# A change to a kernel

A Trainium2 kernel in raw Bass. Each change is traced through the code before it is run; then its result is given, and at the end why.

## The inputs

From the reference program:

~~~python
kernel_name = 'mk_gnn_ffn_d1_gnn_r32_0107b0'
~~~

The reference program's inputs, by name, type and shape:

~~~text
x: float32 [625, 256]
src: int32 [20000]
dst: int32 [20000]
L0_gnn_W0: float32 [512, 256]
L0_gnn_b0: float32 [256]
L0_gnn_W1: float32 [512, 256]
L0_gnn_b1: float32 [256]
L0_gnn_W2: float32 [512, 256]
L0_gnn_b2: float32 [256]
L0_gnn_Wf: float32 [1024, 256]
L0_gnn_bf: float32 [256]
L0_ffn_Wg: float32 [256, 8]
L0_ffn_bg: float32 [8]
L0_ffn_W1: float32 [8, 256, 512]
L0_ffn_b1: float32 [8, 512]
L0_ffn_W2: float32 [8, 512, 256]
L0_ffn_b2: float32 [8, 256]
~~~

## The kernel

This version passes the check below. Parts that the changes do not touch are left out, as marked.

~~~python
import concourse.bass as bass
from concourse import mybir
from contextlib import ExitStack
import numpy as np
NODES = 625
EDGES = 20000
D = 256
LEVELS = 3
EXPERTS = 8
HID = 512
EPS = 1e-5
P = 128
NT = -(-NODES // P)
NPAD = NT * P
USED = NODES + NODES % 2
LAST = NODES - (NT - 1) * P
EVEN = LAST // 16 * 16
KC = D // P
HC = HID // P
EP = 125
ET = EDGES // EP
EH = 2
EQ = ET // EH
assert EP * ET == EDGES and EQ * EH == ET and EQ <= P
CT = 4
UNITS = ET // CT
UNROLL = 8
RING = 4
TURNS = UNITS // UNROLL
PANES = 4
TURN_W = (9, 10, 13, 17, 19)
CHUNKS = UNROLL + 2 * (UNITS - UNROLL)
KSLOT = NT * max(TURN_W) * CT
SPLIT = 3 * P
SPLIT_CHUNK = UNROLL + 2 * (UNITS - 2 * UNROLL)
def chunks_of(u):
    if u < UNROLL:
        return [(u, 0, CT)]
    k = UNROLL + 2 * (u - UNROLL)
    return [(k, 0, CT // 2), (k + 1, CT // 2, CT // 2)]
def chunks_before(u):
    return chunks_of(u)[0][0] if u < UNITS else CHUNKS
def turn_of_chunk(k):
    return 0 if k < UNROLL else 1 + (k - UNROLL) // (2 * UNROLL)
WD = 36
GRING = 2
AW = NPAD + WD
MAX_PASSES = -(-NODES // WD)
KEY = 1024
assert 2 * CT * EP < 4096
assert GRING * NT * WD * CT <= RING * KSLOT
WARM_GATE, WARM_ROUTE, WARM_GATHER = 6, 40, 28
ROUND = float(2 ** 30)
NOT_PICKED = 4096.0
MAX_TILES = (2 * NODES + EXPERTS * (P - 1)) // P
SLOT_TILES = MAX_TILES + 1
SPARE = NODES
FIXED = (2 * NODES + EXPERTS * P // 2) // P
AHEAD = 5
assert AHEAD < FIXED < MAX_TILES and FIXED % 4 == 1 and SPARE + P <= NPAD + P
def build(nc, x, src, dst, W, B, Wf, bf, Wg, bg, W1, b1, W2, b2, out):
    f32, f32r = mybir.dt.float32, mybir.dt.float32r
    bf16, i32, i16, u32 = mybir.dt.bfloat16, mybir.dt.int32, mybir.dt.int16, mybir.dt.uint32
    ALU = mybir.AluOpType
    ACT = mybir.ActivationFunctionType
    AX = mybir.AxisListType
    ds = bass.ds
    ctx = ExitStack()
    with ctx:
        def sb(name, shape, dt, scope=ctx):
            return scope.enter_context(nc.sbuf_tensor(name, shape, dt))
        def sem(name):
            return ctx.enter_context(nc.semaphore(name))
        w1_sb = sb("w1_sb", [P, EXPERTS, KC, HID], f32)
        w2_sb = sb("w2_sb", [P, EXPERTS, HC, D], f32)
        wg_sb = sb("wg_sb", [P, KC, EXPERTS], f32)
        bg_bc = sb("bg_bc", [P, EXPERTS], f32)
        x_sb = sb("x_sb", [P, NT, D], f32)
        x1_sb = sb("x1_sb", [P, NT, D], f32)
        ident = sb("ident", [P, P], f32)
        ones_sq = sb("ones_sq", [P, P], f32r)
        ones_bf = sb("ones_bf", [P, P], bf16)
        tri_bf = sb("tri_bf", [P, P], bf16)
        stats = sb("stats", [P, NT, 6], f32)
        mv = sb("mv", [P, NT, 2], f32)
        std = sb("std", [P, NT], f32)
        rstd = sb("rstd", [P, NT], f32)
        var_eps = sb("var_eps", [P, NT], f32)
        newton = sb("newton", [P, NT], f32)
        shift = sb("shift", [P, NT], f32)
        iota_lo = sb("iota_lo", [P, P, CT], i16)
        x2_rows = nc.dram_tensor("x2_rows", (NPAD + P, D), f32, kind="Internal").ap()
        iota_pos = sb("iota_pos", [P, P, 2 * NT], bf16)
        count_lo = sb("count_lo", [P, P], i16)
        count_key = sb("count_key", [P, NT, max(TURN_W)], i16)
        gnn = ExitStack()
        z0 = sb("z0", [P, KC, NPAD], f32, gnn)
        ht_hi = sb("ht_hi", [P, KC, NPAD], f32r, gnn)
        ht_lo = sb("ht_lo", [P, KC, NPAD], f32r, gnn)
        hot_lo = sb("hot_lo", [EP, RING, P, CT], bf16, gnn)
        hot_key = sb("hot_key", [EP, RING * KSLOT], bf16, gnn)
        key_tables = sb("key_tables", [P, NT * sum(TURN_W) * CT], i16, gnn)
        diag = sb("diag", [P, NT, P], f32, gnn)
        w_stage = sb("w_stage", [P, 3, KC, D], f32, gnn)
        w_hi = sb("w_hi", [P, 2, KC, 3 * D], f32r, gnn)
        w_lo = sb("w_lo", [P, 2, KC, 3 * D], f32r, gnn)
        b_level = sb("b_level", [P, LEVELS - 1, D], f32, gnn)
        b0_col = sb("b0_col", [P, KC], f32, gnn)
        a_f = sb("a_f", [P, NT, AW], f32, gnn)
        a_hi = sb("a_hi", [P, NT, AW], f32r, gnn)
        cnt_f = sb("cnt_f", [P, NPAD], f32, gnn)
        deg_col = sb("deg_col", [P, NT], f32, gnn)
        rdeg_col = sb("rdeg_col", [P, NT], f32, gnn)
        ys_f = sb("ys_f", [P, NT, D], f32, gnn)
        ut_hi = sb("ut_hi", [P, KC, NPAD], f32r, gnn)
        ut_lo = sb("ut_lo", [P, KC, NPAD], f32r, gnn)
        ys_hi = sb("ys_hi", [P, NT, D], f32r, gnn)
        ys_lo = sb("ys_lo", [P, NT, D], f32r, gnn)
        xn = x1_sb
        src_nat = sb("src_nat", [EQ, EH, EP], i32, gnn)
        dst_nat = sb("dst_nat", [EQ, EH, EP], i32, gnn)
        hi_nat = sb("hi_nat", [EQ, EH, EP], i32, gnn)
        lo_nat = sb("lo_nat", [EQ, EH, EP], i32, gnn)
        edge_nat = sb("edge_nat", [EQ, 2, EH, EP], f32, gnn)
        edge_key = sb("edge_key", [EP, ET], f32, gnn)
        edge_rel = sb("edge_rel", [EP, 2, ET], i16, gnn)
        span = sb("span", [EQ, 2], f32, gnn)
        span_diag = sb("span_diag", [EQ, 2, EQ], f32, gnn)
        span_bc = sb("span_bc", [P, 2, CHUNKS], f32, gnn)
        base_i = sb("base_i", [1, CHUNKS], i32, gnn)
        limit = sb("limit", [1, CHUNKS], f32, gnn)
        base_floor = sb("base_floor", [1, CHUNKS], f32, gnn)
        over = sb("over", [1, CHUNKS], f32, gnn)
        flags = sb("flags", [1, 2 * CHUNKS], f32, gnn)
        meta = sb("meta", [1, 1], f32, gnn)
        meta_i = sb("meta_i", [1, 1], i32, gnn)
        edge_turn = sb("edge_turn", [EP, 2, UNROLL * CT], i16, gnn)
        steps = sb("steps", [1, MAX_PASSES], f32, gnn)
        passes_i = sb("passes_i", [1, 1], i32, gnn)
        gnn.close()
        ffn = ExitStack()
        b1_bc = sb("b1_bc", [P, EXPERTS, HID], f32, ffn)
        b2_bc = sb("b2_bc", [P, EXPERTS, D], f32, ffn)
        xc_t = sb("xc_t", [P, KC, NPAD], f32, ffn)
        mean_sum = sb("mean_sum", [P, NT, EXPERTS], f32, ffn)
        score = sb("score", [P, NT, EXPERTS], f32, ffn)
        best = sb("best", [P, NT, 8], f32, ffn)
        best_id = sb("best_id", [P, NT, 8], u32, ffn)
        iota_e = sb("iota_e", [P, NT, EXPERTS], f32, ffn)
        pick = sb("pick", [P, 2, NT, EXPERTS], f32, ffn)
        both_bf = sb("both_bf", [P, NT, EXPERTS], bf16, ffn)
        std_sum = sb("std_sum", [P, NT], f32, ffn)
        rstd_half = sb("rstd_half", [P, NT], f32, ffn)
        bias_std = sb("bias_std", [P, NT, EXPERTS], f32, ffn)
        not_picked = sb("not_picked", [P, NT, EXPERTS], f32, ffn)
        slots_up = sb("slots_up", [P, EXPERTS], f32, ffn)
        slot_end = sb("slot_end", [P, EXPERTS + 1], f32, ffn)
        round_off = sb("round_off", [P, EXPERTS], f32, ffn)
        slot = sb("slot", [P, NT, EXPERTS], f32, ffn)
        slot_pick = sb("slot_pick", [P, 2, NT, EXPERTS], f32, ffn)
        slot_1 = sb("slot_1", [P, 2, NT], f32, ffn)
        slot_i = sb("slot_i", [P, 2, NT], i32, ffn)
        tile_pos_i = sb("tile_pos_i", [P, 2, 2, NT], i32, ffn)
        tile_pos = sb("tile_pos", [P, 2, 2, NT], bf16, ffn)
        place_0 = sb("place_0", [P, NT], f32, ffn)
        place_1 = sb("place_1", [P, NT], f32, ffn)
        from_1 = sb("from_1", [P, 2, NT], f32, ffn)
        in_1 = sb("in_1", [P, 2, NT], f32, ffn)
        in_tile = sb("in_tile", [P, 2, SLOT_TILES, NT], bf16, ffn)
        tile_start = sb("tile_start", [1, SLOT_TILES], f32, ffn)
        tile_no = sb("tile_no", [P, SLOT_TILES], bf16, ffn)
        row_part = sb("row_part", [P, 2, NT], bf16, ffn)
        hot_place = sb("hot_place", [P, P, 2 * NT], bf16, ffn)
        row_in_tile = sb("row_in_tile", [P, 2, 2, SLOT_TILES, NT], bf16, ffn)
        spare_row = sb("spare_row", [P, 1], f32, ffn)
        unused = sb("unused", [P, SLOT_TILES], f32, ffn)
        row_high = sb("row_high", [P, SLOT_TILES], f32, ffn)
        row_1 = sb("row_1", [P, SLOT_TILES], f32, ffn)
        row_of = sb("row_of", [P, SLOT_TILES], i32, ffn)
        past = sb("past", [1, SLOT_TILES, EXPERTS], f32, ffn)
        owner = sb("owner", [1, SLOT_TILES + 1], f32, ffn)
        owner_i = sb("owner_i", [1, SLOT_TILES + 1], i32, ffn)
        iota_p = sb("iota_p", [P, P], f32, ffn)
        hot_slot = sb("hot_slot", [P, 2, NT, P], f32, ffn)
        x2_f = sb("x2_f", [P, NT, D], f32, ffn)
        xg = sb("xg", [P, FIXED, D], f32, ffn)
        row_get = sb("row_get", [P, 1], i32, ffn)
        xt = sb("xt", [P, KC, 2 * P], f32, ffn)
        h_pre = sb("h_pre", [P, 2, HID], f32, ffn)
        h_act = sb("h_act", [P, 2, HID], f32, ffn)
        h_t = sb("h_t", [P, HC, P], f32, ffn)
        warm = sb("warm", [P, NT], f32, ffn)
        y_sb = sb("y_sb", [P, 4, D], f32, ffn)
        ffn.close()
        bank = [ctx.enter_context(nc.psum_tensor(f"bank{i}", [P, 512], f32)) for i in range(2)]
        cnt_ps = ctx.enter_context(nc.psum_tensor("cnt_ps", [P, 1024], f32))
        bank += [cnt_ps[:, 0:512], cnt_ps[:, 512:1024]]
        bank += [ctx.enter_context(nc.psum_tensor("bank4", [P, 512], f32))]
        g_ps = [ctx.enter_context(nc.psum_tensor(f"g_ps{i}", [P, 512], f32)) for i in range(3)]
        def g_tile(t):
            return g_ps[t // 2][:, (t % 2) * D:(t % 2) * D + D]
        dst_in = sem("dst_in")
        src_in = sem("src_in")
        flagged = sem("flagged")
        x_in = sem("x_in")
        small_in = sem("small_in")
        w_in = [sem(f"w_in{l}") for l in range(LEVELS + 1)]
        ffn_w_in = sem("ffn_w_in")
        b1_in = sem("b1_in")
        b2_in = sem("b2_in")
        consts = sem("consts")
        x_zeroed = sem("x_zeroed")
        pool_chain = sem("pool_chain")
        w_split = sem("w_split")
        bf_added = sem("bf_added")
        u_zeroed = sem("u_zeroed")
        ffn_consts = sem("ffn_consts")
        vec = sem("vec")
        edge_lo_done = sem("edge_lo_done")
        edge_hi_done = sem("edge_hi_done")
        pos_ready = sem("pos_ready")
        edge_nat_done = sem("edge_nat_done")
        span_ready = sem("span_ready")
        span_ps = sem("span_ps")
        span_read = sem("span_read")
        max_read = sem("max_read")
        edge_t_done = sem("edge_t_done")
        edge_col_done = sem("edge_col_done")
        edge_key_done = sem("edge_key_done")
        tables = sem("tables")
        base_ready = sem("base_ready")
        a_zeroed = sem("a_zeroed")
        w_diffed = sem("w_diffed")
        w_hi_done = sem("w_hi_done")
        w1_diffed = sem("w1_diffed")
        w1_hi_done = sem("w1_hi_done")
        hot_made = sem("hot_made")
        pane_done = sem("pane_done")
        gen_ready = sem("gen_ready")
        gen_zeroed = sem("gen_zeroed")
        gen_base = sem("gen_base")
        gen_turn = sem("gen_turn")
        gen_step = sem("gen_step")
        gen_hot = sem("gen_hot")
        gen_free = sem("gen_free")
        gen_done = sem("gen_done")
        gen_written = sem("gen_written")
        gen_moved = sem("gen_moved")
        gen_complete = sem("gen_complete")
        pass_begun = sem("pass_begun")
        var_ready = sem("var_ready")
        std_ready = sem("std_ready")
        rstd_ready = sem("rstd_ready")
# ... lines 254 to 290 left out
        get_taken = sem("get_taken")
        x_got = [sem(f"x_got{b}") for b in range(FIXED)]
        x_t_done = sem("x_t_done")
        scattered = sem("scattered")
        xt_ready = sem("xt_ready")
        up_done = sem("up_done")
# ... lines 297 to 311 left out
        HALVES = [(0, 3 * P), (3 * P, NPAD)]
        Z_OUT = [(h, c) for h in range(2) for c in range(KC)]
        def part(i):
            (h, c) = Z_OUT[i]
            return slice(HALVES[h][0], min(HALVES[h][1], USED)), c
        def xn_bank(i):
            (a, b) = HALVES[Z_OUT[i][0]]
            return (bank[2], bank[3], bank[4], g_ps[0])[i][:, 0:b - a]
        def z_bank(i):
            cols, _ = part(i)
            return bank[i][:, 0:cols.stop - cols.start]
        def z0_bank(i):
            cols, _ = part(i)
            return (bank[2], bank[3], bank[0], bank[1])[i][:, 0:cols.stop - cols.start]
        def cnt_bank(h):
            (a, b) = HALVES[h]
            return g_ps[h][:, 0:b - a]
        def own0_bank(i):
            cols, _ = part(i)
            return (g_ps[0], bank[4])[i % 2][:, 0:cols.stop - cols.start]
        def ys_bank(l, t):
            return bank[(4, 2, 3, 2, 3)[t] if l == 0 else (4, 2, 3)[t % 3]][:, 0:D]
        COLS = [slice(0, SPLIT), slice(SPLIT, NPAD)]
        def gather_ps(h):
            return (bank[0], g_ps[1])[h][:, 0:D].rearrange("p (k s) -> p k s", k=KC)
        def rest_of_tiles(eng, least=0):
            return eng.value_load(owner_i[0:1, SLOT_TILES:SLOT_TILES + 1], min_val=least, max_val=MAX_TILES - FIXED)
        def experts_of(kind, a, b):
            _, ids = nc.values_load_multi_w_load_instructions(
                owner_i[0:1, a:b], engines=(kind,), min_val=0, max_val=EXPERTS - 1,
                skip_runtime_bounds_check_because="a count of at most EXPERTS, cut to EXPERTS - 1 just above")
            return ids
        def xc_bank(t):
            return (bank[0], bank[1], g_ps[0], g_ps[1], bank[0])[t][:, 0:D]
        def up_bank(s):
            return (bank[1], g_ps[0])[s % 2]
        def expert_of(eng, s):
            return eng.value_load(owner_i[0:1, ds(s, 1)], min_val=0, max_val=EXPERTS - 1)
        def pane(k):
            return (bank[0], bank[1], g_ps[1], g_ps[2])[k % PANES][:, 0:NT * TURN_W[turn_of_chunk(k)]]
        def hot_keys(u, n=1):
            w, r = TURN_W[u // UNROLL], u % RING
            slots = hot_key[:].rearrange("p (r f) -> p r f", r=RING)
            return slots[:, r:r + n, 0:NT * w * CT].rearrange("p r (w i) -> p r w i", i=CT)
        def turn_keys(g):
            o = NT * sum(TURN_W[:g]) * CT
            return key_tables[:, o:o + NT * TURN_W[g] * CT].rearrange("p (n w i) -> p n w i", n=NT, i=CT)
        iota_key = key_tables[:, 0:NT * WD * CT].rearrange("p (f i) -> p f i", i=CT)
        gen_span = diag[:, 0:2, 0:UNITS]
        gen_width, gen_base_i = over[:, 0:UNITS], base_i[:, 0:UNITS]
        needed, widest, passes = flags[:, 0:MAX_PASSES], flags[:, CHUNKS:CHUNKS + 1], meta[:]
        def gen_keys():
            return hot_key[:, 0:GRING * NT * WD * CT].rearrange("p (r w i) -> p r w i", r=GRING, i=CT)
        def gen_pane(c):
            return bank[c % 2][:, 0:NT * WD].rearrange("p (n w) -> p n w", n=NT)
        def pass_count(eng):
            return eng.value_load(passes_i[0:1, 0:1], min_val=1, max_val=MAX_PASSES)
        def general(eng):
            return eng.value_load(meta_i[0:1, 0:1], min_val=0, max_val=1)
        def gen_start(eng, c):
            return eng.value_load(gen_base_i[0:1, ds(c, 1)], min_val=0, max_val=NPAD)
        def edge_cols(a):
            return bank[3 + a][0:EP, 0:ET].rearrange("p (j q) -> p q j", j=EH)
        def span_cols(a):
            return (bank[2], g_ps[0])[a][:, 0:EQ]
        @block.sync
        def _(sp):
            def load_weights(l):
                if l < LEVELS:
                    sp.dma_start(w_stage[:, 0:2, :, :],
                                 W[l].rearrange("(h k p) d -> p h k d", h=2, k=KC)).then_inc(w_in[l], 16)
                sp.dma_start(w_stage[:, 2, :, :],
                             Wf[l * D:(l + 1) * D, :].rearrange("(k p) d -> p k d", k=KC)).then_inc(w_in[l], 16)
            sp.dma_start(dst_nat[:], dst.rearrange("(q j e) -> q j e", j=EH, e=EP)).then_inc(dst_in, 16)
            sp.dma_start(src_nat[:], src.rearrange("(q j e) -> q j e", j=EH, e=EP)).then_inc(src_in, 16)
            sp.wait_ge(x_zeroed, 1)
            sp.dma_start(x_sb[:, 0:NT - 1, :], x_rows).then_inc(x_in, 16)
            sp.dma_start(x_sb[0:EVEN, NT - 1, :], x[(NT - 1) * P:(NT - 1) * P + EVEN, :]).then_inc(x_in, 16)
            sp.dma_start(x_sb[EVEN:LAST, NT - 1, :], x[(NT - 1) * P + EVEN:NODES, :]).then_inc(x_in, 16)
            load_weights(0)
            for l in range(1, LEVELS):
                sp.dma_start(b_level[:, l - 1, :], B[l].partition_broadcast(P)).then_inc(small_in, 16)
            sp.dma_start(b0_col[:], B[0].rearrange("(k p) -> p k", k=KC), allow_slow_non_contiguous=True)\
                .then_inc(b0_in, 16)
            sp.dma_start(wg_sb[:], Wg.rearrange("(k p) e -> p k e", k=KC)).then_inc(ffn_w_in, 16)
            sp.dma_start(bg_bc[:], bg.partition_broadcast(P)).then_inc(ffn_w_in, 16)
            for e in range(EXPERTS):
                sp.dma_start(w1_sb[:, e, :, :], W1[e].rearrange("(k p) h -> p k h", k=KC)).then_inc(ffn_w_in, 16)
                sp.dma_start(w2_sb[:, e, :, :], W2[e].rearrange("(k p) d -> p k d", k=HC)).then_inc(ffn_w_in, 16)
            for l in range(1, LEVELS + 1):
                sp.wait_ge(w_split, l + 1)
                load_weights(l)
                if l == 2:
                    sp.wait_ge(g_added, 1)
                    sp.wait_ge(ut_ready, 4)
                    sp.wait_ge(consts, 9)
                    for e in range(EXPERTS):
                        sp.dma_start(b1_bc[:, e, :], b1[e].partition_broadcast(P)).then_inc(b1_in, 16)
                    sp.dma_start(b2_bc[:], b2.rearrange("e d -> (e d)").partition_broadcast(P)
                                 .rearrange("p (e d) -> p e d", e=EXPERTS)).then_inc(b2_in, 16)
            sp.wait_ge(x1_ready, NT)
            sp.dma_start(out[0:(NT - 1) * P, :].rearrange("(t p) d -> p t d", p=P), x1_sb[:, 0:NT - 1, :])\
                .then_inc(x1_stored, 16)
            sp.dma_start(out[(NT - 1) * P:(NT - 1) * P + EVEN, :], x1_sb[0:EVEN, NT - 1, :]).then_inc(x1_stored, 16)
            sp.dma_start(out[(NT - 1) * P + EVEN:NODES, :], x1_sb[EVEN:LAST, NT - 1, :]).then_inc(x1_stored, 16)
            sp.dma_start(out[SPARE:, :], x1_sb[:, 0, :]).then_inc(x1_stored, 16)
            sp.wait_ge(x2_f_done, NT)
            sp.dma_start(x2_rows[0:NPAD, :].rearrange("(t p) d -> p t d", p=P), x2_f[:]).then_inc(x2_stored, 16)
            sp.dma_start(x2_rows[NPAD:, :], x2_f[:, 0, :]).then_inc(x2_stored, 16)
            sp.wait_ge(experts_ready, 1)
            rest = rest_of_tiles(sp)
            sp.wait_ge(scattered, rest * 16 + FIXED * 16)
            sp.sem_inc(all_scattered, 1)
        @block.gpsimd
        def _(pool):
            n = [0]
            def chain(ins):
                n[0] += 1
                ins.then_inc(pool_chain, 1)
                pool.wait_ge(pool_chain, n[0])
            pool.memset(x_sb[:, NT - 1, :], 0.0).then_inc(x_zeroed, 1)
            chain(pool.memset(ident[:], 0.0))
            pool.affine_select(out=ident[:], in_=ident[:], compare_op=ALU.not_equal, fill=1.0, base=0,
                               pattern=[[-1, P]], channel_multiplier=1).then_inc(consts, 1)
            pool.iota(count_lo[:], pattern=[[1, P]], base=0, channel_multiplier=0,
                      allow_small_or_imprecise_dtypes=True).then_inc(consts, 1)
            pool.iota(count_key[:], pattern=[[KEY, NT], [1, max(TURN_W)]], base=0, channel_multiplier=0,
                      allow_small_or_imprecise_dtypes=True).then_inc(consts, 1)
            pool.memset(ones_sq[:].bitcast(f32), 1.0).then_inc(consts, 1)
            pool.memset(base_floor[:, 0:SPLIT_CHUNK], 0.0)
            pool.memset(base_floor[:, SPLIT_CHUNK:], float(SPLIT))
            for g, w in enumerate(TURN_W):
                last = pool.memset(limit[:, chunks_before(g * UNROLL):chunks_before((g + 1) * UNROLL)], float(w))
            last.then_inc(consts, 1)
            pool.memset(ones_bf[:], 1.0).then_inc(consts, 1)
            pool.iota(steps[:], pattern=[[WD, MAX_PASSES]], base=0, channel_multiplier=0,
                      allow_small_or_imprecise_dtypes=True).then_inc(consts, 1)
            pool.wait_ge(edge_hi_done, 1)
            pool.memset(a_f[:], 0.0).then_inc(a_zeroed, 1)
            chain(pool.memset(tri_bf[:], 0.0))
            pool.affine_select(out=tri_bf[:], in_=tri_bf[:], compare_op=ALU.is_ge, fill=1.0, base=0,
                               pattern=[[-1, P]], channel_multiplier=1).then_inc(consts, 1)
            pool.memset(ut_hi[:, :, USED:].bitcast(f32), 0.0).then_inc(u_zeroed, 1)
            pool.memset(ut_lo[:, :, USED:].bitcast(f32), 0.0).then_inc(u_zeroed, 1)
            def split_weights(l):
                r = l % 2
                pool.wait_ge(w_in[l], 32 if l < LEVELS else 16)
                if l >= 2:
                    pool.wait_ge(z_done, 4 * (l - 1))
                    pool.wait_ge(g_added, l - 1)
                parts = [(2, w_stage[:, 2, :, :])]
                if l < LEVELS:
                    chain(pool.tensor_tensor(w_stage[:, 0, :, :], w_stage[:, 0, :, :], w_stage[:, 1, :, :], ALU.subtract))
                    parts = [(0, w_stage[:, 1, :, :]), (1, w_stage[:, 0, :, :]), (2, w_stage[:, 2, :, :])]
                for i, part in parts:
                    pool.tensor_copy(w_hi[:, r, :, i * D:(i + 1) * D], part).then_inc(pool_chain, 1)
                    n[0] += 1
                pool.wait_ge(pool_chain, n[0])
                for i, part in parts:
                    pool.tensor_tensor(w_lo[:, r, :, i * D:(i + 1) * D], part,
                                       w_hi[:, r, :, i * D:(i + 1) * D].bitcast(f32), ALU.subtract)\
                        .then_inc(pool_chain, 1)
                    n[0] += 1
                pool.wait_ge(pool_chain, n[0])
                pool.sem_inc(w_split, 1)
            pool.wait_ge(span_read, 2)
            pool.wait_ge(max_read, 2)
            pool.wait_ge(consts, 5)
            lo, hi = span_bc[0:1, 0, :], span_bc[0:1, 1, :]
            chain(pool.tensor_tensor(over[:], hi, limit[:], ALU.subtract))
            chain(pool.tensor_tensor(flags[:, 0:CHUNKS], over[:], lo, ALU.subtract))
            chain(pool.tensor_tensor(flags[:, CHUNKS:2 * CHUNKS - 2], hi[:, 0:CHUNKS - 2], lo[:, 2:], ALU.subtract))
            pool.tensor_scalar(flags[:, 2 * CHUNKS - 2:], lo[:, SPLIT_CHUNK:SPLIT_CHUNK + 2], -1.0,
                               float(SPLIT - 1), ALU.mult, ALU.add).then_inc(flagged, 1)
            pool.wait_ge(xn_ready, NT)
            pool.dma_start(x_sb[:], bf.unsqueeze(0).unsqueeze(0).broadcast_to((P, NT, D)), accum_op=ALU.add)\
                .then_inc(bf_added, 16)
            pool.wait_ge(a_added, 2 * NT)
            pool.wait_ge(w_in[1], 32)
            pool.tensor_tensor(w_stage[:, 0, :, :], w_stage[:, 0, :, :], w_stage[:, 1, :, :], ALU.subtract)\
                .then_inc(w1_diffed, 1)
            for i, n_hi in ((0, 1), (1, 3), (2, 3)):
                pool.wait_ge(w1_hi_done, n_hi)
                if i == 1:
                    pool.wait_ge(w1_diffed, 1)
                last = pool.tensor_tensor(w_lo[:, 1, :, i * D:(i + 1) * D], w_stage[:, (1, 0, 2)[i], :, :],
                                          w_hi[:, 1, :, i * D:(i + 1) * D].bitcast(f32), ALU.subtract)
            last.then_inc(w_split, 1)
            pool.iota(iota_key.rearrange("p (n w) i -> p n w i", n=NT),
                      pattern=[[KEY, NT], [1, WD], [0, CT]], base=0, channel_multiplier=0,
                      allow_small_or_imprecise_dtypes=True).then_inc(consts, 1)
            split_weights(2)
            pool.iota(iota_pos[:], pattern=[[1, P], [0, 2 * NT]], base=0, channel_multiplier=0,
                      allow_small_or_imprecise_dtypes=True).then_inc(pos_ready, 1)
            split_weights(3)
            pool.wait_ge(x1_ready, NT)
            small = dict(allow_small_or_imprecise_dtypes=True)
            pool.iota(iota_e[:], pattern=[[0, NT], [1, EXPERTS]], base=0, channel_multiplier=0, **small)\
                .then_inc(ffn_consts, 1)
            pool.memset(round_off[:], -ROUND).then_inc(ffn_consts, 1)
            pool.memset(slot_end[:], 0.0).then_inc(ffn_consts, 1)
            pool.wait_ge(ffn_consts, 3)
            pool.affine_select(out=iota_e[:], in_=iota_e[:], compare_op=ALU.is_ge, fill=-1.0, base=NODES - 1,
                               pattern=[[-P, NT], [0, EXPERTS]], channel_multiplier=-1).then_inc(ffn_consts, 1)
            pool.iota(iota_p[:], pattern=[[1, P]], base=1, channel_multiplier=0, **small).then_inc(ffn_consts, 1)
            pool.iota(tile_start[:], pattern=[[P, SLOT_TILES]], base=0, channel_multiplier=0, **small)\
                .then_inc(ffn_consts, 1)
            pool.iota(tile_no[:], pattern=[[1, SLOT_TILES]], base=1, channel_multiplier=0, **small).then_inc(ffn_consts, 1)
            pool.iota(row_part[:, 0, :], pattern=[[1, NT]], base=0, channel_multiplier=0, **small).then_inc(ffn_consts, 1)
            pool.iota(row_part[:, 1, :], pattern=[[0, NT]], base=1, channel_multiplier=1, **small).then_inc(ffn_consts, 1)
            pool.iota(spare_row[:], pattern=[[0, 1]], base=SPARE + 1, channel_multiplier=1, **small).then_inc(ffn_consts, 1)
            pool.wait_ge(rows_ready, 1)
            pool.wait_ge(x2_stored, 32)
            def gather(b, rows):
                pool.indirect_dma_start(
                    out=xg[:, b, :], out_offset=None, in_=x2_rows,
                    in_offset=bass.IndirectOffsetOnAxis(ap=rows, axis=0)).then_inc(x_got[b], 16)
            def scatter(b, rows):
                pool.indirect_dma_start(
                    out=out, out_offset=bass.IndirectOffsetOnAxis(ap=rows, axis=0),
                    in_=y_sb[:, b, :], in_offset=None, compute_op=ALU.add).then_inc(scattered, 16)
            for s in range(2, AHEAD):
                gather(s, row_of[:, s:s + 1])
            pool.wait_ge(x1_stored, 64)
            for s in range(FIXED):
                if s:
                    pool.wait_ge(scattered, s * 16)
                pool.wait_ge(y_ready, s + 1)
                scatter(s % 4, row_of[:, s:s + 1])
                if AHEAD + s < FIXED:
                    gather(AHEAD + s, row_of[:, AHEAD + s:AHEAD + s + 1])
            with pool.If(rest_of_tiles(pool) > 0):
                with pool.Fori(0, rest_of_tiles(pool, 1)) as i:
                    s = i + FIXED
                    pool.wait_ge(y_ready, s)
                    pool.tensor_copy(row_get[:], row_of[:, ds(s, 1)]).then_inc(get_taken, 1)
                    pool.wait_ge(get_taken, i + 1)
                    pool.wait_ge(scattered, s * 16)
                    pool.sem_inc(pool_turn, 1)
                    gather(0, row_get[:])
                    pool.wait_ge(y_ready, s + 1)
                    pool.sem_inc(pool_turn, 1)
                    scatter(0, row_get[:])
        @block.scalar
        def _(act):
            act.wait_ge(consts, 1)
            act.activation(std[:], ident[:, 0:NT], ACT.Sqrt)
            act.activation(a_hi[:, 2:, :], ident[:, 0:1].unsqueeze(2).broadcast_to((P, NT - 2, AW)), ACT.Copy,
                           scale=0.0).then_inc(a_zeroed, 1)
            def key_table(g):
                w = TURN_W[g]
                act.copy(turn_keys(g), count_key[:, :, 0:w].unsqueeze(3).broadcast_to((P, NT, w, CT)))\
                    .then_inc(tables, 1)
            act.wait_ge(consts, 2)
            act.copy(iota_lo[:], count_lo[:].unsqueeze(2).broadcast_to((P, P, CT))).then_inc(tables, 1)
            act.wait_ge(edge_lo_done, 1)
            act.copy(edge_nat[:, 0, :, :], lo_nat[:]).then_inc(edge_nat_done, 1)
            act.wait_ge(consts, 3)
            key_table(0)
            act.wait_ge(edge_t_done, 1)
            act.copy(edge_rel[:, 0, :].rearrange("p (q j) -> p q j", j=EH), edge_cols(0)).then_inc(edge_col_done, 1)
            key_table(1)
            act.wait_ge(a_zeroed, 3)
            act.wait_ge(base_ready, 1)
            def chunk_starts(a):
                _, starts = nc.values_load_multi_w_load_instructions(
                    base_i[0:1, a:a + 8], engines=(mybir.EngineType.Activation,), min_val=0, max_val=NODES - 1,
                    skip_runtime_bounds_check_because="the least of a chunk's node numbers, which are below NODES")
                return starts
            def write_pair(g, a, starts):
                for k in (a, a + 1):
                    act.wait_ge(pane_done, k + 1)
                    if k >= 2:
                        act.wait_ge(a_written, k - 1)
                    act.copy((a_hi, a_f)[k % 2][:, :, ds(starts[k - a], TURN_W[g])],
                             pane(k).rearrange("p (n w) -> p n w", n=NT)).then_inc(a_written, 1)
            def write_chunks(g, a, b):
                for a in range(a, b, 8):
                    starts = chunk_starts(a)
                    for k in range(a, a + 8, 2):
                        write_pair(g, k, starts[k - a:k - a + 2])
            def xn_row(t):
                act.activation(xn[:, t, :], x_sb[:, t, :], ACT.Identity, bias=shift[:, t:t + 1], scale=rstd[:, t:t + 1])\
                    .then_inc(xn_ready, 1)
            def w_upper(i):
                act.copy(w_hi[:, 0, :, i * D:(i + 1) * D], w_stage[:, (1, 0, 2)[i], :, :]).then_inc(w_hi_done, 1)
            def ht_upper(i):
                (h, c) = Z_OUT[i]
                act.wait_ge(xn_t_done, i + 1)
                a, b = HALVES[h]
                act.copy(ht_hi[:, c, a:b], xn_bank(i)).then_inc(ht_hi_done, 1)
            def own0_out(i):
                cols, c = part(i)
                act.wait_ge(own0_ps, i + 1)
                act.activation(z0[:, c, cols], own0_bank(i), ACT.Identity, bias=b0_col[:, c:c + 1])\
                    .then_inc(own0_ready, 1)
            def ys_upper(l, t):
                if l:
                    act.wait_ge(ys_f_ready, (l - 1) * NT + t + 1)
                    act.copy(ys_hi[:, t, :], ys_f[:, t, :]).then_inc(ys_hi_done, 1)
                    return
                act.wait_ge(ys_done, t + 1)
                act.copy(ys_hi[:, t, :], ys_bank(l, t)).then_inc(ys_hi_done, 1)
            starts = chunk_starts(0)
            write_pair(0, 0, starts[0:2])
            write_pair(0, 2, starts[2:4])
            act.wait_ge(var_ready, 1)
            act.activation(std[:], var_eps[:], ACT.Sqrt).then_inc(std_ready, 1)
            write_pair(0, 4, starts[4:6])
            key_table(2)
            write_pair(0, 6, starts[6:8])
            act.wait_ge(edge_col_done, 3)
            act.copy(edge_key[:].rearrange("p (q j) -> p q j", j=EH), edge_cols(1)).then_inc(edge_key_done, 1)
            act.wait_ge(w_in[0], 32)
            w_upper(0)
            starts = chunk_starts(8)
            write_pair(1, 8, starts[0:2])
            act.wait_ge(rstd_ready, 1)
            xn_row(0)
            write_pair(1, 10, starts[2:4])
            xn_row(1)
            write_pair(1, 12, starts[4:6])
            xn_row(2)
            write_pair(1, 14, starts[6:8])
            starts = chunk_starts(16)
            act.wait_ge(w_diffed, 1)
            w_upper(1)
            write_pair(1, 16, starts[0:2])
            xn_row(3)
            write_pair(1, 18, starts[2:4])
            xn_row(4)
            ht_upper(0)
            write_pair(1, 20, starts[4:6])
            ht_upper(1)
            write_pair(1, 22, starts[6:8])
            starts = chunk_starts(24)
            key_table(3)
            write_pair(2, 24, starts[0:2])
            write_pair(2, 26, starts[2:4])
            ht_upper(2)
            ht_upper(3)
            write_pair(2, 28, starts[4:6])
            w_upper(2)
            write_pair(2, 30, starts[6:8])
            key_table(4)
            def write_units(g, u):
                starts = chunk_starts(chunks_before(u))
                for j in range(2):
                    write_pair(g, chunks_before(u) + 2 * j, starts[2 * j:2 * j + 2])
                return starts[4:]
            def write_rest(g, u, starts):
                for j in range(2):
                    write_pair(g, chunks_before(u) + 2 * j, starts[2 * j:2 * j + 2])
            rest = write_units(2, 20)
            ys_upper(0, 0)
            write_rest(2, 22, rest)
            ys_upper(0, 1)
            act.wait_ge(b0_in, 16)
            rest = write_units(3, 24)
            ys_upper(0, 2)
            write_rest(3, 26, rest)
            own0_out(0)
            rest = write_units(3, 28)
            ys_upper(0, 3)
            write_rest(3, 30, rest)
            own0_out(1)
            rest = write_units(4, 32)
            ys_upper(0, 4)
            write_rest(4, 34, rest)
            own0_out(2)
            rest = write_units(4, 36)
            write_rest(4, 38, rest)
            own0_out(3)
            def w1_upper(i):
                act.copy(w_hi[:, 1, :, i * D:(i + 1) * D], w_stage[:, (1, 0, 2)[i], :, :]).then_inc(w1_hi_done, 1)
            act.wait_ge(w_in[1], 32)
            w1_upper(0)
            w1_upper(2)
            def gen_write_turn(turn, g):
                for c in range(UNROLL):
                    start = gen_start(act, g * UNROLL + c)
                    act.wait_ge(gen_written, turn * UNROLL + (c + 2))
                    act.wait_ge(gen_done, turn * UNROLL + (c + 1))
                    act.copy(a_f[:, :, ds(start, WD)], gen_pane(c)).then_inc(gen_written, 1)
            act.wait_ge(meta_ready, 1)
            with act.If(general(act) > 0):
                act.sem_inc(gen_written, 2)
                act.wait_ge(gen_ready, 1)
                with act.Fori(0, pass_count(act)) as v:
                    act.wait_ge(gen_base, v + 1)
                    act.sem_inc(pass_begun, 1)
                    with act.Fori(0, TURNS) as g:
                        gen_write_turn(v * TURNS + g, g)
                act.drain().then_inc(gen_complete, 1)
            act.wait_ge(cnt_done, 1)
            for h in (1, 0):
                if h == 0:
                    act.wait_ge(own0_scaled, 2)
                act.copy(cnt_f[:, slice(*HALVES[h])], cnt_bank(h)).then_inc(cnt_read, 1)
            act.wait_ge(w1_diffed, 1)
            w1_upper(1)
            for l in range(LEVELS):
                for i in range(4):
                    cols, c = part(i)
                    if l == 0:
                        act.wait_ge(z0_ready, i + 1)
                    else:
                        act.wait_ge(z_done, 4 * l + i + 1)
                    act.activation(ut_hi[:, c, cols], z0[:, c, cols] if l == 0 else z_bank(i), ACT.Relu)\
                        .then_inc(ut_hi_done, 1)
                if l < LEVELS - 1:
                    for t in range(NT):
                        ys_upper(l + 1, t)
            for i in range(NT):
                act.wait_ge(xc_t_ps, i + 1)
                act.copy(xc_t[:, :, i * P:(i + 1) * P], xc_bank(i).rearrange("p (k s) -> p k s", k=KC))\
                    .then_inc(xc_t_ready, 1)
            act.wait_ge(var_ready, 2)
            act.activation(std[:], var_eps[:], ACT.Sqrt).then_inc(std_ready, 1)
            act.wait_ge(shift_ready, 2)
            for t in range(NT):
                act.activation(x2_f[:, t, :], x1_sb[:, t, :], ACT.Identity, bias=shift[:, t:t + 1], scale=rstd[:, t:t + 1])\
                    .then_inc(x2_f_done, 1)
            act.activation(warm[:], std[:], ACT.Gelu)
            def x_transposed(s, h):
                act.wait_ge(x_t_done, s - 1)
                act.copy(xt[:, :, h * P:(h + 1) * P], bank[0][:, 0:D].rearrange("p (k s) -> p k s", k=KC))\
                    .then_inc(xt_ready, 1)
            def gelu(s, h):
                act.wait_ge(pre_ready, s + 1)
                act.activation(h_act[:, h, :], h_pre[:, h, :], ACT.Gelu).then_inc(act_ready, 1)
            def h_transposed(s):
                act.wait_ge(t_done, s + 1)
                act.copy(h_t[:], bank[2].rearrange("p (k s) -> p k s", k=HC)).then_inc(h_t_ready, 1)
            def x_gathered(h):
                act.wait_ge(gathered, h + 1)
                act.copy(xt[:, :, h * P:(h + 1) * P], gather_ps(h)).then_inc(xt_ready, 1)
# ... lines 749 to 753 left out
            x_transposed(2, 0)
            for s in range(1, FIXED):
                h_transposed(s)
                if s + 2 < FIXED:
                    x_transposed(s + 2, s % 2)
                if s + 1 < FIXED:
                    gelu(s + 1, (s + 1) % 2)
            act.wait_ge(experts_ready, 1)
            with act.If(rest_of_tiles(act) > 0):
                with act.Fori(0, rest_of_tiles(act, 1)) as i:
                    s = i + FIXED
                    x_transposed(s, 0)
                    gelu(s, 0)
                    h_transposed(s)
        @block.vector
        def _(dve):
            n = [0]
            def mark(ins):
                n[0] += 1
                ins.then_inc(vec, 1)
            def wait_marked():
                dve.wait_ge(vec, n[0])
            def chain(ins):
                mark(ins)
                wait_marked()
# ... lines 779 to 790 left out
            def read_span(a, op, done):
                dve.tensor_reduce(span_bc[:, a, 0:UNROLL], span_cols(a)[:, 0:2 * UNROLL].rearrange("p (c h) -> p c h", h=2),
                                  AX.X, op).then_inc(done, 1)
                dve.tensor_copy(span_bc[:, a, UNROLL:], span_cols(a)[:, 2 * UNROLL:]).then_inc(done, 1)
            def relative_keys(t0, c0, c1):
                n_i = CT if c0 == 0 else CT // 2
                q0, q1 = t0 // EH, (t0 + (c1 - c0) * n_i) // EH
                rel = edge_rel[:, 1, t0:t0 + (c1 - c0) * n_i].rearrange("p (c q j) -> p c q j", c=c1 - c0, j=EH)
                key = edge_cols(1)[:, q0:q1, :].rearrange("p (c q) j -> p c q j", c=c1 - c0)
                lo = span_bc[0:EP, 0, c0:c1].unsqueeze(2).unsqueeze(3).broadcast_to((EP, c1 - c0, n_i // EH, EH))
                dve.tensor_tensor(rel, key, lo, ALU.subtract).then_inc(edge_col_done, 1)
# ... lines 802 to 856 left out
            def w_lower(i):
                dve.wait_ge(w_hi_done, i + 1)
                return dve.tensor_tensor(w_lo[:, 0, :, i * D:(i + 1) * D], w_stage[:, (1, 0, 2)[i], :, :],
                                         w_hi[:, 0, :, i * D:(i + 1) * D].bitcast(f32), ALU.subtract)
            def ht_lower(i):
                (a, b), c = HALVES[Z_OUT[i][0]], Z_OUT[i][1]
                dve.wait_ge(ht_hi_done, i + 1)
                dve.tensor_tensor(ht_lo[:, c, a:b], xn_bank(i), ht_hi[:, c, a:b].bitcast(f32),
                                  ALU.subtract).then_inc(ht_ready, 1)
# ... lines 866 to 883 left out
            def ys_lower(l, t):
                dve.wait_ge(ys_hi_done, l * NT + t + 1)
                if l == 0:
                    dve.tensor_tensor(ys_lo[:, t, :], ys_bank(l, t), ys_hi[:, t, :].bitcast(f32),
                                      ALU.subtract).then_inc(ys_ready, 1)
                else:
                    dve.tensor_tensor(ys_lo[:, t, :], ys_f[:, t, :], ys_hi[:, t, :].bitcast(f32), ALU.subtract)\
                        .then_inc(ys_ready, 1)
            def ys_full(l, t):
                dve.wait_ge(ys_done, l * NT + t + 1)
                dve.scalar_tensor_tensor(ys_f[:, t, :], ys_bank(l, t), rdeg_col[:, t:t + 1], b_level[:, l - 1, :],
                                         ALU.mult, ALU.add).then_inc(ys_f_ready, 1)
            def add_halves(h, ready):
                dve.wait_ge(a_written, ready)
                for u in range(NT):
                    dve.tensor_tensor(a_hi[:, u, COLS[h]], a_hi[:, u, COLS[h]].bitcast(f32), a_f[:, u, COLS[h]],
                                      ALU.add).then_inc(a_added, 1)
# ... lines 901 to 915 left out
            def gen_windows():
                dve.tensor_tensor(edge_rel[:, 1, :].rearrange("p (c i) -> p c i", i=CT),
                                  edge_key[:].rearrange("p (c i) -> p c i", i=CT),
                                  gen_span[0:EP, 0, :].unsqueeze(2).broadcast_to((EP, UNITS, CT)), ALU.subtract)
                dve.tensor_copy(gen_base_i, gen_span[0:1, 0, :]).then_inc(gen_base, 1)
# ... lines 921 to 967 left out
            def scale_own0(i):
                cols, c = part(i)
                dve.wait_ge(own0_ready, i + 1)
                if i == 2:
                    dve.wait_ge(cnt_read, 1)
                dve.tensor_tensor(z0[:, c, cols], z0[:, c, cols],
                                  cnt_bank(Z_OUT[i][0])[:, 0:cols.stop - cols.start], ALU.mult).then_inc(own0_scaled, 1)
            def add_gathered(i):
                cols, c = part(i)
                dve.wait_ge(own0_scaled, i + 1)
                dve.wait_ge(z_done, i + 1)
                dve.tensor_tensor(z0[:, c, cols], z0[:, c, cols], z0_bank(i), ALU.add).then_inc(z0_ready, 1)
            def ut_lower(l, i):
                cols, c = part(i)
                dve.wait_ge(ut_hi_done, 4 * l + i + 1)
                dve.scalar_tensor_tensor(ut_lo[:, c, cols], z0[:, c, cols] if l == 0 else z_bank(i), 0.0,
                                         ut_hi[:, c, cols].bitcast(f32), ALU.max, ALU.subtract).then_inc(ut_ready, 1)
# ... lines 985 to 1074 left out
            def one_hot(h, place, a, b):
                dve.tensor_tensor(hot_slot[:, h, a:b, :], iota_p[:].unsqueeze(1).broadcast_to((P, b - a, P)),
                                  place[:, a:b].unsqueeze(2).broadcast_to((P, b - a, P)), ALU.is_equal)\
                    .then_inc(hot_ready, 1)
# ... lines 1079 to 1086 left out
            mark(dve.tensor_reduce(owner[:, 0:SLOT_TILES], past[:], AX.X, ALU.add))
            mark(dve.tensor_scalar(owner[:, SLOT_TILES:], slot_end[0:1, EXPERTS:], 1.0 / P, -float(FIXED), ALU.mult, ALU.add))
            mark(dve.tensor_reduce(slot_1[:], slot_pick[:], AX.X, ALU.add))
            wait_marked()
# ... lines 1091 to 1100 left out
            def add_b1(s, h, e):
                dve.wait_ge(up_done, s + 1)
                dve.tensor_tensor(h_pre[:, h, :], up_bank(h)[:, :], b1_bc[:, ds(e, 1), :], ALU.add).then_inc(pre_ready, 1)
            def add_b2(s, b, e):
                dve.wait_ge(down_done, s + 1)
                dve.tensor_tensor(y_sb[:, b, :], bank[3][:, 0:D], b2_bc[:, ds(e, 1), :], ALU.add).then_inc(y_ready, 1)
# ... lines 1107 to 1124 left out
            dve.tensor_tensor(row_in_tile[:].rearrange("p c k s t -> p c (k s) t"),
                              in_tile[:].rearrange("p k s t -> p (k s) t").unsqueeze(1).broadcast_to(parts_of),
                              row_part[:].unsqueeze(2).broadcast_to(parts_of), ALU.mult).then_inc(row_pairs_ready, 1)
            e_of = e_of + experts_of(mybir.EngineType.DVE, 2, FIXED)
            dve.wait_ge(row_ps, 1)
            high, low = bank[4][:, 0:SLOT_TILES], bank[4][:, SLOT_TILES:2 * SLOT_TILES]
# ... lines 1131 to 1137 left out
            dve.wait_ge(b2_in, 16)
            for s in range(FIXED):
                if s and s + 1 < FIXED:
                    dve.wait_ge(act_ready, s)
                    add_b1(s + 1, (s + 1) % 2, e_of[s + 1])
                if s >= 4:
                    dve.wait_ge(scattered, 16 * (s - 3))
                add_b2(s, s % 4, e_of[s])
            with dve.If(rest_of_tiles(dve) > 0):
                with dve.Fori(0, rest_of_tiles(dve, 1)) as i:
                    s = i + FIXED
                    e = expert_of(dve, s)
                    dve.wait_ge(act_ready, s)
                    add_b1(s, 0, e)
                    dve.wait_ge(scattered, s * 16)
                    add_b2(s, 0, e)
        @block.tensor
        def _(pe):
            def exact3(out_, lhs, rhs, first, last):
                (lh, ll), (rh, rl) = lhs, rhs
                pe.matmul(out_, lh, rh, start=first, stop=False, skip_group_check=True)
                pe.matmul(out_, lh, rl, start=False, stop=False, skip_group_check=True)
                return pe.matmul(out_, ll, rh, start=False, stop=last, skip_group_check=True)
            def keep_clock(n):
                for _ in range(n):
                    pe.matmul(bank[3][:, 0:P], ones_bf[:], ones_bf[:], start=True, stop=True)
# ... lines 1164 to 1172 left out
            def ys_product(l, t):
                r, cols, o = l % 2, slice(t * P, (t + 1) * P), ys_bank(l, t)
                (hi, lo) = (ht_hi, ht_lo) if l == 0 else (ut_hi, ut_lo)
                for k in range(KC):
                    last = exact3(o, (hi[:, k, cols], lo[:, k, cols]),
                                  (w_hi[:, r, k, 0:D], w_lo[:, r, k, 0:D]), k == 0, k == KC - 1)
                last.then_inc(ys_done, 1)
            def own0_product(i):
                cols, c = part(i)
                m = slice(D + c * P, D + (c + 1) * P)
                for k in range(KC):
                    last = exact3(own0_bank(i), (w_hi[:, 0, k, m], w_lo[:, 0, k, m]),
                                  (ht_hi[:, k, cols], ht_lo[:, k, cols]), k == 0, k == KC - 1)
                last.then_inc(own0_ps, 1)
            def g_product(l, t, hi, lo, first=False):
                r, cols = l % 2, slice(t * P, (t + 1) * P)
                for k in range(KC):
                    last = exact3(g_tile(t), (hi[:, k, cols], lo[:, k, cols]),
                                  (w_hi[:, r, k, 2 * D:], w_lo[:, r, k, 2 * D:]), first and t % 2 == 0 and k == 0,
                                  l in (0, LEVELS) and k == KC - 1)
                return last
# ... lines 1194 to 1203 left out
            def sum_turn(g):
                for u in range(g * UNROLL, (g + 1) * UNROLL):
                    sum_unit(u)
# ... lines 1207 to 1219 left out
            def xn_transposes(i):
                h, c = Z_OUT[i]
                a, b = HALVES[h]
                for t in range(a // P, b // P):
                    pe.wait_ge(xn_ready, t + 1)
                    last = pe.transpose(xn_bank(i)[:, t * P - a:(t + 1) * P - a], xn[:, t, c * P:(c + 1) * P], ident[:])
                last.then_inc(xn_t_done, 1)
            def sum_pair(u):
                sum_unit(u)
                sum_unit(u + 1)
# ... lines 1230 to 1262 left out
            def degrees(h, ones, a_t):
                cols = slice(*HALVES[h])
                for u in range(NT):
                    pe.wait_ge(a_added, h * NT + u + 1)
                    yield pe.matmul(cnt_bank(h), ones, a_t[:, u, cols], start=u == 0, stop=u == NT - 1,
                                    skip_group_check=True)
# ... lines 1269 to 1318 left out
            def own_part(l, i):
                cols, c = part(i)
                for k in range(KC):
                    exact3(z_bank(i), (w_hi[:, l % 2, k, D + c * P:D + (c + 1) * P],
                                       w_lo[:, l % 2, k, D + c * P:D + (c + 1) * P]),
                           (ut_hi[:, k, cols], ut_lo[:, k, cols]), k == 0, False)
            def add_h(l):
                for t in range(NT):
                    step = g_product(l, t, ut_hi, ut_lo, l == 1)
                step.then_inc(g_added, 1)
# ... lines 1329 to 1376 left out
            def x1_transposes(t):
                pe.wait_ge(x1_ready, t + 1)
                for k in range(KC):
                    last = pe.transpose(xc_bank(t)[:, k * P:(k + 1) * P], x1_sb[:, t, k * P:(k + 1) * P], ident[:])
                last.then_inc(xc_t_ps, 1)
            def gate(t):
                pe.wait_ge(xc_t_ready, t + 1)
                o = bank[4][:, t * EXPERTS:(t + 1) * EXPERTS]
                for k in range(KC):
                    last = pe.matmul(o, xc_t[:, k, t * P:(t + 1) * P], wg_sb[:, k, :], start=k == 0, stop=k == KC - 1,
                                     skip_group_check=True)
                return last
# ... lines 1389 to 1411 left out
            def gather(h):
                for t in range(NT):
                    if t in (0, 3):
                        pe.wait_ge(hot_ready, 3 if h else 1 + t // 3)
                    for k in range(KC):
                        last = pe.matmul(gather_ps(h)[:, k, :], x2_f[:, t, k * P:(k + 1) * P], hot_slot[:, h, t, :],
                                         start=t == 0 and k == 0, stop=t == NT - 1, skip_group_check=True)
                last.then_inc(gathered, 1)
            def up(s, h, e):
                pe.wait_ge(xt_ready, s + 1)
                for k in range(KC):
                    last = pe.matmul(up_bank(h)[:, :], xt[:, k, h * P:(h + 1) * P], w1_sb[:, ds(e, 1), k, :],
                                     start=k == 0, stop=k == KC - 1)
                last.then_inc(up_done, 1)
            def transpose_x(b, n_got):
                pe.wait_ge(x_got[b], n_got * 16)
                for k in range(KC):
                    last = pe.transpose(bank[0][:, k * P:(k + 1) * P], xg[:, b, k * P:(k + 1) * P], ident[:])
                last.then_inc(x_t_done, 1)
            def transpose_h(s, h):
                pe.wait_ge(act_ready, s + 1)
                for k in range(HC):
                    last = pe.transpose(bank[2][:, k * P:(k + 1) * P], h_act[:, h, k * P:(k + 1) * P], ident[:])
                last.then_inc(t_done, 1)
            def down(s, e):
                pe.wait_ge(h_t_ready, s + 1)
                for k in range(HC):
                    last = pe.matmul(bank[3][:, 0:D], h_t[:, k, :], w2_sb[:, ds(e, 1), k, :], start=k == 0,
                                     stop=k == HC - 1)
                last.then_inc(down_done, 1)
# ... lines 1442 to 1447 left out
            gather(1)
            e_of = e_of + experts_of(mybir.EngineType.PE, 2, FIXED)
            transpose_h(0, 0)
            pe.wait_ge(row_pairs_ready, 2)
# ... lines 1452 to 1456 left out
            up(1, 1, e_of[1])
            for s in range(FIXED):
                if s:
                    transpose_h(s, s % 2)
                    if s + 1 < FIXED:
                        up(s + 1, (s + 1) % 2, e_of[s + 1])
                    if s + 2 < FIXED:
                        transpose_x(s + 2, 1)
                    pe.wait_ge(y_ready, s)
# ... lines 1466 to 1468 left out
            with pe.If(rest_of_tiles(pe) > 0):
                with pe.Fori(0, rest_of_tiles(pe, 1)) as i:
                    s = i + FIXED
                    e = expert_of(pe, s)
                    transpose_x(0, i + 1)
# ... lines 1474 to 1477 left out
_INS = ["x", "src", "dst"] + [f"L0_gnn_{n}" for n in ("W0", "b0", "W1", "b1", "W2", "b2", "Wf", "bf")] \
    + [f"L0_ffn_{n}" for n in ("Wg", "bg", "W1", "b1", "W2", "b2")]
def kernel(**inputs):
# ... lines 1481 to 1484 left out
    for name in _INS:
        a = np.ascontiguousarray(inputs[name])
        arrays[f"in_{name}"] = a
        ap[name] = nc.dram_tensor(f"in_{name}", a.shape, mybir.dt.from_np(a.dtype), kind="ExternalInput").ap()
    out = nc.dram_tensor("out_rows", (SPARE + P, D), mybir.dt.float32, kind="ExternalOutput").ap()
# ... lines 1490 to 1493 left out
    r = run_bass_kernel_spmd(nc, [arrays], core_ids=[0])
    return r.results[0]["out_rows"][:NODES]
~~~

## The check

Each version is built for the chip and then run in the instruction-level simulator with its race detector on. The run must end, and the outputs must be finite and agree with the reference within bounds. A version can fail by a data race, a semaphore race, a deadlock, NaN or inf, wrong values, a read of memory that it has not written, or a refusal by the build. The simulator fills memory that was never written with NaN and refuses most reads of bytes that still belong to an earlier tile. The race detector takes semaphore waits and drains, with what follows from them, as order. Queue order serves between TensorE's matmuls and transposes, except in the row-tile case below; on another engine it does not order a compute instruction's write after an earlier compute instruction's read, whatever the distance. It also counts as data races, when nothing orders them, two engines on one PSUM bank and 32-partition quadrant, reads included; two matmuls from different row tiles of one tiling mode into one bank and quadrant; and two Pool instructions in which different Q7 cores both read or both write the same 16 partitions, the cores being counted from each operand's start partition. A wait on an engine's compute instruction covers its earlier compute instructions. Most reads of SBUF or PSUM bytes last written under another tensor's name are refused, padding included.

## Change 1, to the kernel above

~~~diff
--- before.py
+++ after.py
@@ -55,7 +55,7 @@
 MAX_TILES = (2 * NODES + EXPERTS * (P - 1)) // P
 SLOT_TILES = MAX_TILES + 1
 SPARE = NODES
-FIXED = (2 * NODES + EXPERTS * P // 2) // P
+FIXED = 9
 AHEAD = 5
 assert AHEAD < FIXED < MAX_TILES and FIXED % 4 == 1 and SPARE + P <= NPAD + P
 def build(nc, x, src, dst, W, B, Wf, bf, Wg, bg, W1, b1, W2, b2, out):
~~~

### Trace

1. There is one hunk. `FIXED` goes from (1250 + 512)//128 = 1762//128 = 13 to 9. It changes `xg` from [P,13,D] to [P,9,D], the length of `x_got`, the unrolled ranges on every engine, the constant subtracted for the leftover count, the start of the dynamic loops, the wait `rest * 16 + FIXED * 16` in sync, and the ranges of `experts_of(…, 2, FIXED)`.

2. Build-time assertions. MAX_TILES = (1250 + 1016)//128 = 17 and SLOT_TILES = 18. `AHEAD < FIXED < MAX_TILES` is 5 < 9 < 17, 9 % 4 is 1, and SPARE + P = 753 is at most 768. All hold.

3. Which tiles remain? 1250 picks need at least ceil(1250/128) = 10 tiles, so `rest` lies in 1..8. `rest_of_tiles` allows a maximum of 17 − 9 = 8. The producer subtracts `float(FIXED)`, so the count follows. With the larger constant the loop could be skipped; now it always runs, probably for several trips.

4. Memory. `xg` shrinks by 4 × 1024 = 4096 bytes per partition, so `row_get`, `xt`, `h_pre`, `h_act`, `h_t`, `warm` and `y_sb` move down 4 KiB over other gnn bytes. Can a gnn reader still be live? `warm` is written after the `x2_f` activations, which follow `x1_ready` and the second statistics pass. `xt` follows `gathered`, and `y_sb` and `row_get` come later still. All gnn products lie before `x1_ready`. The early fills, `b1_bc` and `b2_bc`, precede `xg` and do not move. Each shifted name is written before it is read.

5. Fixed gathers. The first loop gathers 2, 3, 4. Scatter trips s = 0..3 gather 5..8, and s = 4 gives 9 < 9, false. Slots 2..8 each get one 16, and PE's `transpose_x(s + 2, 1)` for s = 0..6 uses the same slots (the first is in part left out). `x_got[0]` stays at zero for the dynamic loop, whose wait is `(i + 1) * 16`. No index reaches 9.

6. Fixed counts. Transposes total 7. ACT trip s = 6 calls `x_transposed(8, 0)`, waiting for 7. Two gathered tiles and seven transposed ones make `xt_ready` 9. Dynamic s = 9 waits for `x_t_done` 8, the first dynamic transpose. `act_ready`, `t_done`, `up_done` and `down_done` likewise stand at 9 after the unrolled part, and each s = 9 wait wants 10.

7. Seam between halves and buffers. The last fixed tile is s = 8: h = 0, `y_sb` slot 8 % 4 = 0. Dynamic tile 9 uses h = 0 and slot 0. DVE's `add_b1(9, 0, e)` follows `act_ready` 9, so gelu 8 has read `h_pre` half 0. `add_b2` follows `scattered` 144, so scatter 8 has read slot 0. A middle fixed trip, s = 5, waits for 32, meaning scatters 0 and 1 are finished, and slot 1 is free. Pool serialises scatters with `s * 16`, so partial increments of two scatters cannot mix.

8. First dynamic trip on Pool: `y_ready` 9, copy `row_of[:, 9]`, `get_taken` 1, `scattered` 144, gather into xg slot 0, then `y_ready` 10 and scatter. PE, ACT and DVE supply `y_ready` 10 without needing Pool beyond the gather and scatter 8. No cycle shows. PE lines inside its loop are left out.

9. Second trip: does `pool.tensor_copy(row_get[:], ...)` overwrite offsets that the previous scatter still reads? `y_ready` 10 is already met; `wait_ge(scattered, s * 16)` stands after the copy. The earlier gather is safe, since its data led to `y_ready` 10. For the scatter, Q7 cores compute descriptors in software, so the offsets are consumed while Pool generates them rather than by the later data movement. The Trainium skill does not say when an indirect DMA's offset operand is released. This is the one place not closed by a printed wait, and it matters from two trips up.

10. Last trip. With, say, 14 tiles, s = 13. Sync waits for 5 × 16 + 144 = 224, exactly 14 scatters. Even rest = 8 gives s = 16, a valid column of `row_of` and of `owner`. The cut of `owner` to 7 is in left-out lines; if it touched the count it would matter only at 17 tiles.

11. Values. Each tile uses the same products, biases and row numbers by either path. `expert_of` reads the same `owner` entries that `experts_of` would. The scatters add serially into `out`.

12. Weighing. Counts, parities and aliases close. The riskiest access is the rewrite of `row_get` behind a scatter, held only by Pool consuming offsets at issue; the riskiest shared buffer, `y_sb` slot 0, is closed by `dve.wait_ge(scattered, s * 16)`. The forecast is a pass, with a data race on `row_get` as the main alternative.

Verdict before the run: it passes the check (chance of passing: 66 in 100).

### Result

The version failed with a data race.

~~~text
RaceCondition: Single-core race (core 0)
WRITE(row_get) without proper synchronization with prior op READ(row_get) that updates scattered to 160, but this WRITE only waited on scattered >= 144.
Prior Instruction I-331 :  PL DMACopy out=[dt.float32@out_rows_set:[[256, 753], [1, 256]]] in=[dt.float32@y_sb_set:[[1024, 128], [1, 256]], dt.int32@row_get_set:[[1, 128], [1, 1]], R[Pool_last_index_329]] queue=qPoolDynamic mode=Copy oob_is_err=True cce_op=AluOpType.add single_packet=False ant_dge_precooked=False  update:S[scattered]+=16
Current Instruction I-310 :  PL TensorCopy out=[dt.int32@row_get_set:[[1, 128], [1, 1]]] in=[dt.int32@row_of_set:R[Pool_tmp_313][[18, 128], [1, 1]]]  update:S[get_taken]++1
~~~

## Trying a fix

Step 9 names this: I-331, the scatter reading `row_get`, raises `scattered` to 160, while I-310, the next trip's `tensor_copy`, has waited only for 144. The repair puts the existing `pool.wait_ge(scattered, s * 16)` before the copy, making the second trip wait for 160.

~~~diff
--- before.py
+++ after.py
@@ -545,7 +545,7 @@
                     s = i + FIXED
                     pool.wait_ge(y_ready, s)
+                    pool.wait_ge(scattered, s * 16)
                     pool.tensor_copy(row_get[:], row_of[:, ds(s, 1)]).then_inc(get_taken, 1)
                     pool.wait_ge(get_taken, i + 1)
-                    pool.wait_ge(scattered, s * 16)
                     pool.sem_inc(pool_turn, 1)
                     gather(0, row_get[:])
~~~

On trip s the wait covers all s scatters issued before it, so the last reader of `row_get` has finished when the copy writes. The earlier gather is covered by `y_ready`. No count or allocation changes, and the awaited scatter was already issued by Pool, so no new cycle arises. The remaining risk is a second fault in the dynamic loop's left-out lines, now run for several trips; that seems small. Chance of passing: 88 in 100.

The patched version passed the check.

The run confirms that, with the wait moved, the check finds no race on `row_get` and no second fault in the dynamic loops; the patched version was not run on a chip. The patch cures the fault and keeps `FIXED = 9`. It adds no wait: the gather already stood behind this one, and now the index copy does too. The printed code shows no other place to mend.

## Why change 1 failed

The deciding rule comes from the check: the race detector takes semaphore waits and drains, with what follows from them, as order; here, on Pool, queue order does not order the copy's write after the earlier scatter's read of `row_get`. What protected these lines before the change was likely the trip count: the loop started at tile 13, and with at most 14 tiles it ran at most once, so no copy followed a scatter from `row_get`.

Harm on a chip is unclear and not run: the GPSIMD page of the Trainium skill says that consecutive Pool instructions are no barrier between Q7 cores.

The trace in hindsight. Step 9 went wrong after finding the exact pair. It noted that `wait_ge(scattered, s * 16)` "stands after the copy", then excused it: "the offsets are consumed while Pool generates them". That is an argument about timing, not a wait or a drain, and step 12 still rested the pass on it. The check's text already settled the point.

Step 3 allowed a single trip (10 tiles) but called several likely, so the second trip deserved full weight. The 144 of steps 7 and 8 and the 224 of step 10 hold on recount. So do the counts of step 6, in part on left-out lines, except that not each wait at `s = 9` wants 10: `dve.wait_ge(act_ready, s)` wants 9, as step 7 has it.

To carry over. When a constant change can raise the trip count of a dynamic loop, run two consecutive trips and check that a wait or a drain, or an order that follows from one, puts every read by the previous trip before the rewrite of that buffer. Here the read left open was an indirect DMA's read of its offsets.
